# A change to a kernel

A Trainium2 kernel in Tile. Each change is traced through the code before it is run; then its result is given, and at the end why.

## The inputs

The reference program's inputs, by name, type and shape:

~~~text
x: float32 [12500, 128]
src: int32 [212500]
dst: int32 [212500]
edge_weight: float32 [212500]
L0_gnn_W1: float32 [128, 128]
L0_gnn_att_src1: float32 [4, 32]
L0_gnn_att_dst1: float32 [4, 32]
L0_gnn_bias1: float32 [128]
L0_gnn_W2: float32 [128, 128]
L0_gnn_att_src2: float32 [4, 32]
L0_gnn_att_dst2: float32 [4, 32]
L0_gnn_bias2: float32 [128]
L1_gnn_Wm: float32 [257, 128]
L1_gnn_bm: float32 [128]
L1_gnn_W1: float32 [256, 128]
L1_gnn_b1: float32 [128]
L1_gnn_W2: float32 [128, 128]
L1_gnn_b2: float32 [128]
~~~

## The kernel

This version passes the check below.

~~~python
from contextlib import ExitStack
import numpy as np
import concourse.bass as bass
import concourse.tile as tile
from concourse import mybir
from concourse._compat import with_exitstack
from concourse.bass import ds
F32 = mybir.dt.float32
I32 = mybir.dt.int32
BF = mybir.dt.bfloat16
AF = mybir.ActivationFunctionType
ALU = mybir.AluOpType
PSUM = bass.MemoryType.PSUM
DRAM = bass.MemoryType.DRAM
P = 128
N = 12500
E = 212500
H = 4
C = 32
T = 16
S = T * P
Q = 2024
NW = -(-E // Q)
NT = -(-N // P) + 1
NPAD = NT * P
FRONT = P
EPAD = FRONT + E + S + 2 * T
TAIL = 20000
BIG = 1.0e30
ROW = P + 2 * H
GROUPS = [1, 2, 4, 8, 15, 15, 15, 15, 15, 15]
@with_exitstack
def body(ctx, tc, xT, xpad, src, dst, ew, W1, W1T, att, bias1, W2, W2T, bias2, Wm, bm, Wu, b1, Wo, b2, out):
    nc = tc.nc
    assert sum(GROUPS) == NW
    cst = ctx.enter_context(tc.tile_pool(name="cst", bufs=1))
    res = ctx.enter_context(tc.tile_pool(name="res", bufs=1))
    gp = ctx.enter_context(tc.tile_pool(name="gp", bufs=4))
    b2p = ctx.enter_context(tc.tile_pool(name="b2p", bufs=2))
    b3p = ctx.enter_context(tc.tile_pool(name="b3p", bufs=3))
    dp = ctx.enter_context(tc.tile_pool(name="dp", bufs=1, space=DRAM))
    ps = ctx.enter_context(tc.tile_pool(name="ps", bufs=2, space=PSUM))
    ps1 = ctx.enter_context(tc.tile_pool(name="ps1", bufs=1, space=PSUM))
    tab1 = dp.tile([NPAD, ROW], F32, name="tab1")
    tab2 = dp.tile([NPAD, ROW], F32, name="tab2")
    ytab = dp.tile([NPAD, P], F32, name="ytab")
    zctab = dp.tile([NPAD, 2 * P], F32, name="zctab")
    iota1 = cst.tile([P, P], F32, name="iota1")
    nc.gpsimd.iota(iota1, pattern=[[1, P]], base=1, channel_multiplier=0,
                   allow_small_or_imprecise_dtypes=True)
    pcol = cst.tile([P, 1], F32, name="pcol")
    nc.gpsimd.iota(pcol, pattern=[[0, 1]], base=1, channel_multiplier=1,
                   allow_small_or_imprecise_dtypes=True)
    qcol = cst.tile([P, 1], F32, name="qcol")
    nc.gpsimd.iota(qcol, pattern=[[0, 1]], base=0, channel_multiplier=Q,
                   allow_small_or_imprecise_dtypes=True)
    ident = cst.tile([P, P], F32, name="ident")
    nc.vector.tensor_scalar(ident, iota1, pcol, None, op0=ALU.is_equal)
    iotab = cst.tile([P, P], BF, name="iotab")
    nc.vector.tensor_copy(iotab, iota1)
    identb = cst.tile([P, P], BF, name="identb")
    nc.vector.tensor_copy(identb, ident)
    ones = cst.tile([P, 1], F32, name="ones")
    nc.vector.memset(ones, 1.0)
    zrow = cst.tile([P, 2 * P], F32, name="zrow")
    nc.vector.memset(zrow, 0.0)
    for k in range(2):
        rows = slice(NPAD - (k + 1) * P, NPAD - k * P)
        nc.scalar.dma_start(tab2[rows, :], zrow[:, :ROW])
        nc.scalar.dma_start(ytab[rows, :], zrow[:, :P])
        nc.scalar.dma_start(zctab[rows, :], zrow)
    look = cst.tile([NW, P + 1], I32, name="look")
    nc.sync.dma_start(look, bass.AP(tensor=dst.tensor, offset=dst.offset + FRONT - P,
                                    ap=[[Q, NW], [1, P + 1]]))
    nz = cst.tile([NW, 1], F32, name="nz")
    nc.vector.tensor_scalar(nz, pcol[:NW], 1.0, None, op0=ALU.is_gt)
    nwf = cst.tile([NW, 1], F32, name="nwf")
    nc.vector.tensor_tensor(nwf, look[:, P:P + 1], nz, op=ALU.mult)
    same = cst.tile([NW, P], F32, name="same")
    nc.vector.tensor_tensor(same, look[:, :P], look[:, P:P + 1].to_broadcast([NW, P]), op=ALU.is_equal)
    delta = cst.tile([NW, 1], F32, name="delta")
    nc.vector.tensor_reduce(delta, same, axis=mybir.AxisListType.X, op=ALU.add)
    wreg = cst.tile([NW, 2], I32, name="wreg")
    nc.vector.tensor_copy(wreg[:, 0:1], nwf)
    nc.vector.tensor_tensor(wreg[:, 1:2], qcol[:NW], delta, op=ALU.subtract)
    nwm1 = cst.tile([NW, 1], F32, name="nwm1")
    nc.vector.tensor_scalar(nwm1, nwf, -1.0, None, op0=ALU.add)
    pnb = ps1.tile([P, 512], F32, name="pnb", tag="acc")
    nc.tensor.matmul(pnb[:, :NW], nwm1.to_broadcast([NW, P]), ident[:NW, :NW], start=True, stop=True)
    nbc = cst.tile([P, NW], F32, name="nbc")
    nc.vector.tensor_copy(nbc, pnb[:, :NW])
    def reg(w, i, lo, hi, after):
        if w == 0:
            return 0
        with ExitStack() as st:
            if after is not None:
                st.enter_context(tc.issue_after(after.ins))
            return nc.sync.value_load(wreg[w:w + 1, i:i + 1], min_val=lo, max_val=hi)
    stored = []
    fetched = []
    def node_reg(w):
        return reg(w, 0, 0, N - 1, stored[-2] if len(stored) > 1 else None)
    def base_reg(w):
        return reg(w, 1, w * Q - P, w * Q, fetched[-3] if len(fetched) > 2 else None)
    def wtile(name, ap, shape):
        t = cst.tile(shape, F32, name=name)
        nc.scalar.dma_start(t, ap)
        return t
    w1e = cst.tile([P, ROW], F32, name="w1e")
    nc.scalar.dma_start(w1e[:, :P], W1)
    w2e = cst.tile([P, ROW], F32, name="w2e")
    nc.scalar.dma_start(w2e[:, :P], W2)
    w1t = wtile("w1t", W1T, [P, P])
    w2t = wtile("w2t", W2T, [P, P])
    attc = wtile("attc", att.rearrange("k p -> p k"), [P, 4])
    bmask = cst.tile([P, H], F32, name="bmask")
    nc.vector.memset(bmask, 0.0)
    for h in range(H):
        nc.vector.memset(bmask[h * C:(h + 1) * C, h:h + 1], 1.0)
    for wt, we, k in ((w1t, w1e, 0), (w2t, w2e, 2)):
        amat = cst.tile([P, 2, H], F32, name=f"amat{k}")
        for i in range(2):
            nc.vector.tensor_scalar(amat[:, i, :], bmask, attc[:, k + i:k + i + 1], None, op0=ALU.mult)
        pa = ps1.tile([P, 512], F32, name="pa", tag="fin")
        nc.tensor.matmul(pa[:, :2 * H], wt, amat.rearrange("p a h -> p (a h)"), start=True, stop=True)
        nc.vector.tensor_copy(we[:, P:], pa[:, :2 * H])
    def brow(name, ap, n=P):
        t = cst.tile([P, n], F32, name=name)
        nc.scalar.dma_start(t, bass.AP(tensor=ap.tensor, offset=ap.offset, ap=[[0, P], [1, n]]))
        return t
    CH = 11
    KT = NT // CH
    for ci in range(CH):
        xc = b2p.tile([P, KT * P], F32, name="xc")
        nc.sync.dma_start(xc, xT[:, ci * KT * P:(ci + 1) * KT * P])
        st = b2p.tile([P, KT, ROW], F32, name="st")
        for g in range(0, KT, 3):
            m = min(3, KT - g)
            pt = ps.tile([P, 512], F32, name="pt", tag="rt")
            for k in range(m):
                nc.tensor.matmul(pt[:, k * ROW:(k + 1) * ROW], xc[:, (g + k) * P:(g + k + 1) * P], w1e,
                                 start=True, stop=True)
            if (g // 3) % 2 == 0:
                nc.scalar.activation(st[:, g:g + m, :].rearrange("p k r -> p (k r)"), pt[:, :m * ROW], AF.Copy)
            else:
                nc.vector.tensor_copy(st[:, g:g + m, :].rearrange("p k r -> p (k r)"), pt[:, :m * ROW])
        nc.sync.dma_start(tab1[ci * KT * P:(ci + 1) * KT * P, :].rearrange("(k p) r -> p k r", p=P), st)
    bias1b = brow("bias1b", bias1)
    bias2b = brow("bias2b", bias2)
    bmb = brow("bmb", bm)
    b2b = brow("b2b", b2)
    wwb = brow("wwb", Wm[2 * P:2 * P + 1, :])
    wsd = cst.tile([P, 2, P], F32, name="wsd")
    nc.scalar.dma_start(wsd[:, 0, :], Wm[P:2 * P, :])
    nc.scalar.dma_start(wsd[:, 1, :], Wm[0:P, :])
    wu = cst.tile([P, 2, P], F32, name="wu")
    nc.scalar.dma_start(wu, Wu.rearrange("(k p) f -> p k f", p=P))
    wo = wtile("wo", Wo, [P, P])
    b1c = wtile("b1c", b1.rearrange("(p o) -> p o", o=1), [P, 1])
    srcs = res.tile([P, NW, T], I32, name="srcs")
    ews = res.tile([P, NW, T], F32, name="ews")
    dl1 = res.tile([P, NW, T], F32, name="dl1")
    dle = res.tile([P, NW, T], F32, name="dle")
    neg = res.tile([P, NW, T], F32, name="neg")
    isend = res.tile([P, NW, T], F32, name="isend")
    leadn = res.tile([P, NW, T], F32, name="leadn")
    neg64 = res.tile([P, NW, H, T], F32, name="neg64")
    dlc = res.tile([P, NW], F32, name="dlc")
    def prep(w0, k):
        d18 = b2p.tile([P, max(GROUPS), T + 2], I32, name="d18")
        for i in range(k):
            r = base_reg(w0 + i)
            nc.sync.dma_start(srcs[:, w0 + i, :], bass.AP(
                tensor=src.tensor, offset=src.offset + FRONT + r, ap=[[T, P], [1, T]]))
            nc.sync.dma_start(d18[:, i, :], bass.AP(
                tensor=dst.tensor, offset=dst.offset + FRONT - 1 + r, ap=[[T, P], [1, T + 2]]))
            fetched.append(nc.sync.dma_start(ews[:, w0 + i, :], bass.AP(
                tensor=ew.tensor, offset=ew.offset + FRONT + r, ap=[[T, P], [1, T]])))
        d = d18[:, :k]
        cur, prv, nxt = d[:, :, 1:T + 1], d[:, :, 0:T], d[:, :, 2:T + 2]
        ws = slice(w0, w0 + k)
        shp = [P, k, T]
        nc.vector.tensor_tensor(dl1[:, ws], cur, nbc[:, ws, None].to_broadcast(shp), op=ALU.subtract)
        nc.vector.tensor_tensor(isend[:, ws], cur, nxt, op=ALU.not_equal)
        nc.vector.tensor_tensor(dle[:, ws], dl1[:, ws], isend[:, ws], op=ALU.mult)
        nc.vector.tensor_tensor(neg[:, ws], cur, prv, op=ALU.is_equal)
        nc.vector.tensor_scalar(neg[:, ws], neg[:, ws], -1.0, BIG, op0=ALU.add, op1=ALU.mult)
        nc.vector.memset(neg[:, ws, 0:1], -BIG)
        lead = b2p.tile([P, max(GROUPS), T], F32, name="lead")[:, :k]
        nc.vector.tensor_tensor(lead, cur, d[:, :, 0:1].to_broadcast(shp), op=ALU.is_equal)
        nc.vector.tensor_scalar(leadn[:, ws], lead, -1.0, BIG, op0=ALU.add, op1=ALU.mult)
        for h in range(H):
            nc.scalar.activation(neg64[:, ws, h, :], neg[:, ws], AF.Copy)
        u = b2p.tile([P, max(GROUPS)], F32, name="u")[:, :k]
        nc.vector.scalar_tensor_tensor(u, isend[:, ws, T - 1], -1.0, lead[:, :, T - 1],
                                       op0=ALU.add, op1=ALU.mult)
        nc.vector.scalar_tensor_tensor(u, u, 1.0, lead[:, :, 0], op0=ALU.add, op1=ALU.mult)
        nc.vector.tensor_tensor(dlc[:, ws], u, dl1[:, ws, 0], op=ALU.mult)
    csm = []
    csl = []
    for i in range(2):
        t = cst.tile([H, P + 1], F32, name=f"csm{i}")
        nc.vector.memset(t[:, 0:1], -BIG)
        csm.append(t)
        t = cst.tile([P, P + 1], F32, name=f"csl{i}")
        nc.vector.memset(t[:, 0:1], -BIG)
        csl.append(t)
    def gather(g, table, w, n):
        for t in range(T):
            nc.gpsimd.indirect_dma_start(
                out=g[:, t, :n], out_offset=None, in_=table,
                in_offset=bass.IndirectOffsetOnAxis(ap=srcs[:, w, t:t + 1], axis=0))
    def split(parts, x, shape):
        rest = b2p.tile(shape, F32, name="rest", tag=f"rest{shape[1]}")
        nc.vector.tensor_copy(parts[0], x)
        nc.vector.tensor_tensor(rest, x, parts[0], op=ALU.subtract)
        nc.vector.tensor_copy(parts[1], rest)
        nc.vector.tensor_tensor(parts[2], rest, parts[1], op=ALU.subtract)
    def onehot(name, labels, k, dtype=F32):
        r = b2p.tile([P, k, P], dtype, name=name, tag=name)
        nc.vector.tensor_tensor(r, iota1[:, None, :].to_broadcast([P, k, P]),
                                labels.to_broadcast([P, k, P]), op=ALU.is_equal)
        return r
    def rstd_of(var):
        lv = b2p.tile([P, 1], F32, name="lv")
        nc.vector.tensor_scalar(lv, var, 1e-5, None, op0=ALU.add)
        ln = b2p.tile([P, 1], F32, name="ln")
        nc.scalar.activation(ln, lv, AF.Ln)
        r0 = b2p.tile([P, 1], F32, name="r0")
        nc.scalar.activation(r0, ln, AF.Exp, scale=-0.5)
        a = b2p.tile([P, 1], F32, name="nr")
        nc.vector.tensor_tensor(a, r0, r0, op=ALU.mult)
        nc.vector.scalar_tensor_tensor(a, a, -0.5, lv, op0=ALU.mult, op1=ALU.mult)
        nc.vector.scalar_tensor_tensor(a, a, 1.5, r0, op0=ALU.add, op1=ALU.mult)
        return a
    def layernorm(o, r):
        st6 = b2p.tile([P, 6], F32, name="st6")
        nc.vector.bn_stats(st6, r)
        mv = b2p.tile([P, 2], F32, name="mv")
        nc.vector.bn_aggr(mv, st6)
        rs = rstd_of(mv[:, 1:2])
        nc.vector.tensor_scalar(o, r, mv[:, 0:1], rs, op0=ALU.subtract, op1=ALU.mult)
    def transposed(x, name, func=AF.Copy):
        pt = ps1.tile([P, 512], F32, name="p" + name, tag="fin")
        nc.tensor.transpose(pt[:, :P], x, ident)
        o = b2p.tile([P, P], F32, name=name)
        nc.scalar.activation(o, pt[:, :P], func)
        return o
    def gat(layer, w, table, biasb):
        g = gp.tile([P, T, ROW], F32, name="g")
        gather(g, table, w, ROW)
        nr = node_reg(w)
        hn = b3p.tile([P, ROW], F32, name="hn")
        nc.sync.dma_start(hn, table[ds(nr, P), :])
        rb = onehot("rb", dl1[:, w, :, None], T, BF)
        rt = b2p.tile([P, T, P], BF, name="rt")
        for q in range(0, T, 8):
            pt = ps.tile([P, 8, P], BF, name="ptr", tag="rt")
            for t in range(8):
                nc.tensor.transpose(pt[:, t, :], rb[:, q + t, :], identb)
            nc.scalar.activation(rt[:, q:q + 8, :].rearrange("p t e -> p (t e)"),
                                 pt.rearrange("p t e -> p (t e)"), AF.Copy)
        r = b2p.tile([P, T, P], F32, name="r")
        nc.scalar.activation(r.rearrange("p t e -> p (t e)"), rb.rearrange("p t e -> p (t e)"), AF.Copy)
        ad3 = b2p.tile([P, 3, H], BF, name="ad3")
        split([ad3[:, k, :] for k in range(3)], hn[:, P + H:P + 2 * H], [P, H])
        z0 = b2p.tile([P, H], F32, name="z0")
        nc.vector.tensor_tensor(z0, hn[:, P:P + H], hn[:, P + H:P + 2 * H], op=ALU.add)
        es = b2p.tile([P, H], F32, name="es")
        nc.vector.scalar_tensor_tensor(es, z0, 0.2, z0, op0=ALU.mult, op1=ALU.max)
        p1 = ps.tile([P, T, 3 * H], F32, name="p1", tag="pe")
        for t in range(T):
            nc.tensor.matmul(p1[:, t, :], rt[:, t, :], ad3.rearrange("p k h -> p (k h)"), start=True, stop=True)
        z = b2p.tile([P, H, T], F32, name="z")
        nc.vector.tensor_reduce(z.rearrange("p h t -> p t h"), p1.rearrange("p t (k h) -> p t h k", k=3),
                                axis=mybir.AxisListType.X, op=ALU.add)
        nc.vector.tensor_tensor(z, z, g[:, :, P:P + H].rearrange("p t h -> p h t"), op=ALU.add)
        e = b2p.tile([P, H, T], F32, name="e")
        zf, ef = z.rearrange("p h t -> p (h t)"), e.rearrange("p h t -> p (h t)")
        nc.vector.scalar_tensor_tensor(ef, zf, 0.2, zf, op0=ALU.mult, op1=ALU.max)
        f = b2p.tile([P, H, T], F32, name="f")
        nc.vector.tensor_tensor_scan(f.rearrange("p h t -> p (h t)"),
                                     neg64[:, w].rearrange("p h t -> p (h t)"), ef, -BIG,
                                     op0=ALU.add, op1=ALU.max)
        sm = ps.tile([P, 4, P], F32, name="sm", tag="sm")
        nc.tensor.transpose(sm[:H, 0, :], leadn[:, w, T - 1:T].to_broadcast([P, H]), ident)
        pas = b2p.tile([H, P], F32, name="pas")
        nc.scalar.activation(pas, sm[:H, 0, :], AF.Copy)
        nc.tensor.transpose(sm[:H, 1, :], f[:, :, T - 1], ident)
        cs = csm[w % 2]
        nc.vector.tensor_tensor_scan(cs[:, 1:], pas, sm[:H, 1, :], -BIG, op0=ALU.add, op1=ALU.max)
        nc.tensor.transpose(sm[:, 2, :H], cs[:, :P], ident[:H, :H])
        t1 = b2p.tile([P, H, T], F32, name="t1")
        nc.vector.tensor_tensor(t1, sm[:, 2, :H, None].to_broadcast([P, H, T]),
                                leadn[:, w, None, :].to_broadcast([P, H, T]), op=ALU.add)
        nc.vector.tensor_tensor(t1, t1, f, op=ALU.max)
        nc.vector.tensor_tensor(t1, t1, isend[:, w, None, :].to_broadcast([P, H, T]), op=ALU.mult)
        fe = b2p.tile([P, T, 3 * H + 1], BF, name="fe")
        split([fe[:, :, k * H:(k + 1) * H].rearrange("p t h -> p h t") for k in range(3)], t1, [P, H, T])
        nc.scalar.activation(fe[:, :, 3 * H], isend[:, w], AF.Copy)
        for t in range(T):
            nc.tensor.matmul(sm[:, 3, :3 * H + 1], rb[:, t, :], fe[:, t, :], start=(t == 0), stop=(t == T - 1),
                             skip_group_check=True)
        hb = b2p.tile([P, 1], F32, name="hb")
        nc.vector.tensor_scalar(hb, sm[:, 3, 3 * H:3 * H + 1], -1.0, BIG, op0=ALU.add, op1=ALU.mult)
        mx = b2p.tile([P, H], F32, name="mx")
        nc.vector.tensor_reduce(mx, sm[:, 3, :3 * H].rearrange("p (k h) -> p h k", k=3),
                                axis=mybir.AxisListType.X, op=ALU.add)
        nc.vector.scalar_tensor_tensor(mx, mx, hb, es, op0=ALU.add, op1=ALU.max)
        mx3 = b2p.tile([P, 3, H], BF, name="mx3")
        split([mx3[:, k, :] for k in range(3)], mx, [P, H])
        p2 = ps.tile([P, T, 3 * H], F32, name="p2", tag="pe")
        for t in range(T):
            nc.tensor.matmul(p2[:, t, :], rt[:, t, :], mx3.rearrange("p k h -> p (k h)"), start=True, stop=True)
        p2v = b2p.tile([P, H, T], F32, name="p2v")
        nc.vector.tensor_reduce(p2v.rearrange("p h t -> p t h"), p2.rearrange("p t (k h) -> p t h k", k=3),
                                axis=mybir.AxisListType.X, op=ALU.add)
        d = b2p.tile([P, H, T], F32, name="d")
        nc.vector.tensor_tensor(d, e, p2v, op=ALU.min)
        nc.vector.tensor_tensor(d, d, p2v, op=ALU.subtract)
        nc.scalar.activation(g[:, :, P:P + H], d.rearrange("p h t -> p t h"), AF.Exp)
        gh = g[:, :, :P].rearrange("p t (h c) -> p t h c", h=H)
        nc.vector.tensor_tensor(gh, gh, g[:, :, P:P + H, None].to_broadcast([P, T, H, C]), op=ALU.mult)
        acc = ps1.tile([P, 512], F32, name="acc", tag="acc")
        for t in range(T):
            nc.tensor.matmul(acc[:, :P + H], r[:, t, :], g[:, t, :P + H], start=(t == 0), stop=(t == T - 1))
        wself = b2p.tile([P, H], F32, name="wself")
        nc.vector.tensor_tensor(wself, es, mx, op=ALU.subtract)
        nc.scalar.activation(wself, wself, AF.Exp)
        den = b2p.tile([P, H], F32, name="den")
        nc.vector.scalar_tensor_tensor(den, acc[:, P:P + H], 1e-16, wself, op0=ALU.add, op1=ALU.add)
        nc.vector.reciprocal(den, den)
        o = b2p.tile([P, P], F32, name="o")
        oh = o.rearrange("p (h c) -> p h c", h=H)
        nc.vector.tensor_tensor(oh, hn[:, :P].rearrange("p (h c) -> p h c", h=H),
                                wself[:, :, None].to_broadcast([P, H, C]), op=ALU.mult)
        nc.vector.tensor_tensor(o, acc[:, :P], o, op=ALU.add)
        nc.vector.tensor_tensor(oh, oh, den[:, :, None].to_broadcast([P, H, C]), op=ALU.mult)
        nc.vector.tensor_tensor(o, o, biasb, op=ALU.add)
        pf = None
        if layer == 1:
            ot = transposed(o, "ot", AF.Relu)
            pf = ps1.tile([P, 512], F32, name="pf", tag="fin")
            nc.tensor.matmul(pf[:, :ROW], ot, w2e, start=True, stop=True)
            row = b2p.tile([P, ROW], F32, name="row")
            nc.scalar.activation(row, pf[:, :ROW], AF.Copy)
            stored.append(nc.sync.dma_start(tab2[ds(nr, P), :], row))
        else:
            xn = b2p.tile([P, P], F32, name="xn")
            nc.sync.dma_start(xn, xpad[ds(nr, P), :])
            nc.vector.scalar_tensor_tensor(o, o, 0.0, xn, op0=ALU.max, op1=ALU.add)
            zc = b2p.tile([P, 2, P], F32, name="zc")
            layernorm(zc[:, 0, :], o)
            zt = transposed(zc[:, 0, :], "zt")
            pf = ps1.tile([P, 512], F32, name="pf", tag="fin")
            nc.tensor.matmul(pf[:, :2 * P], zt, wsd.rearrange("p k f -> p (k f)"), start=True, stop=True)
            yr = b2p.tile([P, P], F32, name="yr")
            nc.scalar.activation(yr, pf[:, :P], AF.Copy)
            nc.vector.tensor_tensor(zc[:, 1, :], pf[:, P:2 * P], bmb, op=ALU.add)
            nc.sync.dma_start(ytab[ds(nr, P), :], yr)
            stored.append(nc.sync.dma_start(zctab[ds(nr, P), :], zc.rearrange("p k f -> p (k f)")))
    def sage(w):
        g = gp.tile([P, T, ROW], F32, name="g")
        gather(g, ytab, w, P)
        nr = node_reg(w)
        nc.vector.memset(g[:, :, P:P + 1], 1.0)
        zc = b3p.tile([P, 2, P], F32, name="zcl")
        nc.sync.dma_start(zc.rearrange("p k f -> p (k f)"), zctab[ds(nr, P), :])
        re = onehot("r", dle[:, w, :, None], T)
        rc = onehot("rc", dlc[:, w:w + 1, None], 1)
        pm = ps.tile([P, 4, P], F32, name="pm", tag="rt")
        nc.tensor.matmul(pm[:, 0, :], leadn[:, w, T - 1:T].to_broadcast([P, P]), ident, start=True, stop=True)
        pas = b2p.tile([P, P], F32, name="pasl")
        nc.scalar.activation(pas, pm[:, 0, :], AF.Copy)
        zt = transposed(zc[:, 0, :], "ztl")
        for t in range(T):
            nc.vector.scalar_tensor_tensor(g[:, t, :P], wwb, ews[:, w, t:t + 1], g[:, t, :P],
                                           op0=ALU.mult, op1=ALU.add)
            if t:
                nc.vector.scalar_tensor_tensor(g[:, t, :P], g[:, t - 1, :P], neg[:, w, t:t + 1], g[:, t, :P],
                                               op0=ALU.add, op1=ALU.max)
        acc = ps1.tile([P, 512], F32, name="acc", tag="acc")
        for t in range(T):
            nc.tensor.matmul(acc[:, :P + 1], re[:, t, :], g[:, t, :P + 1], start=(t == 0), stop=(t == T - 1))
        pc = ps.tile([P, 4, P], F32, name="pc", tag="sm")
        nc.tensor.transpose(pc[:, 0, :], g[:, T - 1, :P], ident)
        cs = csl[w % 2]
        nc.vector.tensor_tensor_scan(cs[:, 1:], pas, pc[:, 0, :], -BIG, op0=ALU.add, op1=ALU.max)
        nc.tensor.transpose(pc[:, 1, :], cs[:, :P], ident)
        ci = b2p.tile([P, P], F32, name="ci")
        nc.scalar.activation(ci, pc[:, 1, :], AF.Copy)
        nc.tensor.matmul(pc[:, 2, :], rc[:, 0, :], ci, start=True, stop=True)
        pk = ps.tile([P, T, 3 * H], F32, name="pk", tag="pe")
        pkf = pk.rearrange("p t h -> p (t h)")
        nc.tensor.matmul(pkf[:, 0:1], rc[:, 0, :], ones, start=True, stop=True)
        hb = b2p.tile([P, 2], F32, name="hbl")
        nc.vector.tensor_scalar(hb[:, 0:1], pkf[:, 0:1], -1.0, BIG, op0=ALU.add, op1=ALU.mult)
        nc.vector.tensor_copy(hb[:, 1:2], acc[:, P:P + 1])
        a = b2p.tile([P, P], F32, name="a")
        nc.scalar.activation(a, acc[:, :P], AF.Copy)
        nc.vector.scalar_tensor_tensor(a, pc[:, 2, :], hb[:, 0:1], a, op0=ALU.add, op1=ALU.max)
        nc.vector.scalar_tensor_tensor(a, zc[:, 1, :], hb[:, 1:2], a, op0=ALU.mult, op1=ALU.add)
        at = transposed(a, "at")
        ph = ps1.tile([P, 512], F32, name="ph", tag="fin")
        nc.tensor.matmul(ph[:, :P], wu[:, 0, :], zt, start=True, stop=False)
        nc.tensor.matmul(ph[:, :P], wu[:, 1, :], at, start=False, stop=True)
        ht = b2p.tile([P, P], F32, name="ht")
        nc.scalar.activation(ht, ph[:, :P], AF.Relu, bias=b1c)
        po = ps1.tile([P, 512], F32, name="po", tag="fin")
        nc.tensor.matmul(po[:, :P], ht, wo, start=True, stop=True)
        rr = b2p.tile([P, P], F32, name="rr")
        nc.vector.tensor_tensor(rr, po[:, :P], b2b, op=ALU.add)
        nc.vector.tensor_tensor(rr, rr, zc[:, 0, :], op=ALU.add)
        layernorm(rr, rr)
        stored.append(nc.sync.dma_start(out[ds(nr, P), :], rr))
    w0 = 0
    starts = []
    for k in GROUPS:
        starts.append((w0, k))
        w0 += k
    prep(*starts[0])
    prep(*starts[1])
    for gi, (w0, k) in enumerate(starts):
        if gi + 2 < len(starts):
            prep(*starts[gi + 2])
        for w in range(w0, w0 + k):
            gat(1, w, tab1, bias1b)
    for w in range(NW):
        gat(2, w, tab2, bias2b)
    for w in range(NW):
        sage(w)
def kernel(x, src, dst, edge_weight, L0_gnn_W1, L0_gnn_att_src1, L0_gnn_att_dst1, L0_gnn_bias1, L0_gnn_W2,
           L0_gnn_att_src2, L0_gnn_att_dst2, L0_gnn_bias2, L1_gnn_Wm, L1_gnn_bm, L1_gnn_W1, L1_gnn_b1,
           L1_gnn_W2, L1_gnn_b2):
    import concourse.bacc as bacc
    from concourse.bass_utils import run_bass_kernel_spmd
    x, src, dst, edge_weight = (np.asarray(a) for a in (x, src, dst, edge_weight))
    def padded(a, fill_front, fill_tail):
        f = np.full((FRONT,), fill_front, a.dtype)
        t = np.full((EPAD - FRONT - E,), fill_tail, a.dtype)
        return np.concatenate([f, a, t])
    xp = np.concatenate([x, np.zeros((NPAD - N, P), x.dtype)])
    arrays = {
        "xT": np.ascontiguousarray(xp.T),
        "xpad": xp,
        "src": padded(src, 0, 0),
        "dst": padded(dst, -1, TAIL),
        "ew": padded(edge_weight, 0, 0),
        "W1": np.asarray(L0_gnn_W1),
        "W1T": np.ascontiguousarray(np.asarray(L0_gnn_W1).T),
        "att": np.stack([np.asarray(a).reshape(P) for a in
                         (L0_gnn_att_src1, L0_gnn_att_dst1, L0_gnn_att_src2, L0_gnn_att_dst2)]),
        "bias1": np.asarray(L0_gnn_bias1),
        "W2": np.asarray(L0_gnn_W2),
        "W2T": np.ascontiguousarray(np.asarray(L0_gnn_W2).T),
        "bias2": np.asarray(L0_gnn_bias2),
        "Wm": np.asarray(L1_gnn_Wm),
        "bm": np.asarray(L1_gnn_bm),
        "Wu": np.asarray(L1_gnn_W1),
        "b1": np.asarray(L1_gnn_b1),
        "Wo": np.asarray(L1_gnn_W2),
        "b2": np.asarray(L1_gnn_b2),
    }
    nc = bacc.Bacc("TRN2", target_bir_lowering=False, num_devices=1)
    feed, args = {}, {}
    for name, a in arrays.items():
        feed[f"in_{name}_dram"] = a
        args[name] = nc.dram_tensor(f"in_{name}_dram", a.shape, mybir.dt.from_np(a.dtype),
                                    kind="ExternalInput").ap()
    args["out"] = nc.dram_tensor("out_dram", (NPAD, P), F32, kind="ExternalOutput").ap()
    with tile.TileContext(nc) as tc:
        body(tc, **args)
    r = run_bass_kernel_spmd(nc, [feed], core_ids=[0])
    return r.results[0]["out_dram"][:N]
~~~

## The check

Each version is built for the chip and then run in the instruction-level simulator with its race detector on. The run must end, and the outputs must be finite and agree with the reference within bounds. A version can fail by a data race, a semaphore race, a deadlock, NaN or inf, wrong values, a read of memory that it has not written, or a refusal by the build. The simulator fills memory that was never written with NaN and refuses most reads of bytes that still belong to an earlier tile. Tile gives a tile its slot at its first write; tiles of one tag take their slots in the order in which the code first writes them, while other ready work may be reordered; a deadlock over slots is found when the kernel is built.

## Change 1, to the kernel above

~~~diff
--- before.py
+++ after.py
@@ -37,7 +37,7 @@
     res = ctx.enter_context(tc.tile_pool(name="res", bufs=1))
     gp = ctx.enter_context(tc.tile_pool(name="gp", bufs=4))
     b2p = ctx.enter_context(tc.tile_pool(name="b2p", bufs=2))
-    b3p = ctx.enter_context(tc.tile_pool(name="b3p", bufs=3))
+    b3p = ctx.enter_context(tc.tile_pool(name="b3p", bufs=4))
     dp = ctx.enter_context(tc.tile_pool(name="dp", bufs=1, space=DRAM))
     ps = ctx.enter_context(tc.tile_pool(name="ps", bufs=2, space=PSUM))
     ps1 = ctx.enter_context(tc.tile_pool(name="ps1", bufs=1, space=PSUM))
@@ -222,17 +222,18 @@
                                 labels.to_broadcast([P, k, P]), op=ALU.is_equal)
         return r
     def rstd_of(var):
-        lv = b2p.tile([P, 1], F32, name="lv")
-        nc.vector.tensor_scalar(lv, var, 1e-5, None, op0=ALU.add)
-        ln = b2p.tile([P, 1], F32, name="ln")
-        nc.scalar.activation(ln, lv, AF.Ln)
-        r0 = b2p.tile([P, 1], F32, name="r0")
-        nc.scalar.activation(r0, ln, AF.Exp, scale=-0.5)
+        v = b2p.tile([P, 1], F32, name="v")
+        nc.vector.tensor_scalar(v, var, 1e-5, None, op0=ALU.add)
+        y = b2p.tile([P, 1], F32, name="y")
+        yi = y.bitcast(I32)
+        nc.vector.tensor_scalar(yi, v.bitcast(I32), 1, None, op0=ALU.logical_shift_right)
+        nc.vector.tensor_scalar(yi, yi, -1.0, float(0x5F3759DF), op0=ALU.mult, op1=ALU.add)
         a = b2p.tile([P, 1], F32, name="nr")
-        nc.vector.tensor_tensor(a, r0, r0, op=ALU.mult)
-        nc.vector.scalar_tensor_tensor(a, a, -0.5, lv, op0=ALU.mult, op1=ALU.mult)
-        nc.vector.scalar_tensor_tensor(a, a, 1.5, r0, op0=ALU.add, op1=ALU.mult)
-        return a
+        for _ in range(3):
+            nc.vector.scalar_tensor_tensor(a, y, y, v, op0=ALU.mult, op1=ALU.mult)
+            nc.vector.tensor_scalar(a, a, -0.5, 1.5, op0=ALU.mult, op1=ALU.add)
+            nc.vector.tensor_tensor(y, y, a, op=ALU.mult)
+        return y
     def layernorm(o, r):
         st6 = b2p.tile([P, 6], F32, name="st6")
         nc.vector.bn_stats(st6, r)
@@ -246,12 +247,30 @@
         o = b2p.tile([P, P], F32, name=name)
         nc.scalar.activation(o, pt[:, :P], func)
         return o
-    def gat(layer, w, table, biasb):
-        g = gp.tile([P, T, ROW], F32, name="g")
-        gather(g, table, w, ROW)
+    def run(fetch, stages, before=lambda w: None):
+        got, live = [], []
+        for i in range(NW + 4):
+            if i < NW:
+                got.append(fetch(i))
+            if 2 <= i < NW + 2:
+                before(i - 2)
+                live.append(stages(i - 2, got[i - 2]))
+            for gen in live[::-1]:
+                if next(gen, live) is live:
+                    live.remove(gen)
+    def own(layer, w, table):
         nr = node_reg(w)
         hn = b3p.tile([P, ROW], F32, name="hn")
         nc.sync.dma_start(hn, table[ds(nr, P), :])
+        xn = None
+        if layer == 2:
+            xn = b3p.tile([P, P], F32, name="xn")
+            nc.sync.dma_start(xn, xpad[ds(nr, P), :])
+        return nr, hn, xn
+    def gat(layer, w, table, biasb, mine):
+        nr, hn, xn = mine
+        g = gp.tile([P, T, ROW], F32, name="g")
+        gather(g, table, w, ROW)
         rb = onehot("rb", dl1[:, w, :, None], T, BF)
         rt = b2p.tile([P, T, P], BF, name="rt")
         for q in range(0, T, 8):
@@ -271,6 +290,7 @@
         p1 = ps.tile([P, T, 3 * H], F32, name="p1", tag="pe")
         for t in range(T):
             nc.tensor.matmul(p1[:, t, :], rt[:, t, :], ad3.rearrange("p k h -> p (k h)"), start=True, stop=True)
+        yield
         z = b2p.tile([P, H, T], F32, name="z")
         nc.vector.tensor_reduce(z.rearrange("p h t -> p t h"), p1.rearrange("p t (k h) -> p t h k", k=3),
                                 axis=mybir.AxisListType.X, op=ALU.add)
@@ -324,6 +344,7 @@
         acc = ps1.tile([P, 512], F32, name="acc", tag="acc")
         for t in range(T):
             nc.tensor.matmul(acc[:, :P + H], r[:, t, :], g[:, t, :P + H], start=(t == 0), stop=(t == T - 1))
+        yield
         wself = b2p.tile([P, H], F32, name="wself")
         nc.vector.tensor_tensor(wself, es, mx, op=ALU.subtract)
         nc.scalar.activation(wself, wself, AF.Exp)
@@ -346,8 +367,6 @@
             nc.scalar.activation(row, pf[:, :ROW], AF.Copy)
             stored.append(nc.sync.dma_start(tab2[ds(nr, P), :], row))
         else:
-            xn = b2p.tile([P, P], F32, name="xn")
-            nc.sync.dma_start(xn, xpad[ds(nr, P), :])
             nc.vector.scalar_tensor_tensor(o, o, 0.0, xn, op0=ALU.max, op1=ALU.add)
             zc = b2p.tile([P, 2, P], F32, name="zc")
             layernorm(zc[:, 0, :], o)
@@ -359,13 +378,16 @@
             nc.vector.tensor_tensor(zc[:, 1, :], pf[:, P:2 * P], bmb, op=ALU.add)
             nc.sync.dma_start(ytab[ds(nr, P), :], yr)
             stored.append(nc.sync.dma_start(zctab[ds(nr, P), :], zc.rearrange("p k f -> p (k f)")))
-    def sage(w):
+    def own_z(w):
+        nr = node_reg(w)
+        zc = b3p.tile([P, 2, P], F32, name="zcl")
+        nc.sync.dma_start(zc.rearrange("p k f -> p (k f)"), zctab[ds(nr, P), :])
+        return nr, zc
+    def sage(w, mine):
+        nr, zc = mine
         g = gp.tile([P, T, ROW], F32, name="g")
         gather(g, ytab, w, P)
-        nr = node_reg(w)
         nc.vector.memset(g[:, :, P:P + 1], 1.0)
-        zc = b3p.tile([P, 2, P], F32, name="zcl")
-        nc.sync.dma_start(zc.rearrange("p k f -> p (k f)"), zctab[ds(nr, P), :])
         re = onehot("r", dle[:, w, :, None], T)
         rc = onehot("rc", dlc[:, w:w + 1, None], 1)
         pm = ps.tile([P, 4, P], F32, name="pm", tag="rt")
@@ -373,6 +395,7 @@
         pas = b2p.tile([P, P], F32, name="pasl")
         nc.scalar.activation(pas, pm[:, 0, :], AF.Copy)
         zt = transposed(zc[:, 0, :], "ztl")
+        yield
         for t in range(T):
             nc.vector.scalar_tensor_tensor(g[:, t, :P], wwb, ews[:, w, t:t + 1], g[:, t, :P],
                                            op0=ALU.mult, op1=ALU.add)
@@ -393,6 +416,7 @@
         pk = ps.tile([P, T, 3 * H], F32, name="pk", tag="pe")
         pkf = pk.rearrange("p t h -> p (t h)")
         nc.tensor.matmul(pkf[:, 0:1], rc[:, 0, :], ones, start=True, stop=True)
+        yield
         hb = b2p.tile([P, 2], F32, name="hbl")
         nc.vector.tensor_scalar(hb[:, 0:1], pkf[:, 0:1], -1.0, BIG, op0=ALU.add, op1=ALU.mult)
         nc.vector.tensor_copy(hb[:, 1:2], acc[:, P:P + 1])
@@ -420,15 +444,13 @@
         w0 += k
     prep(*starts[0])
     prep(*starts[1])
-    for gi, (w0, k) in enumerate(starts):
-        if gi + 2 < len(starts):
-            prep(*starts[gi + 2])
-        for w in range(w0, w0 + k):
-            gat(1, w, tab1, bias1b)
-    for w in range(NW):
-        gat(2, w, tab2, bias2b)
-    for w in range(NW):
-        sage(w)
+    first = {w0: gi for gi, (w0, _) in enumerate(starts)}
+    def more(w):
+        if w in first and first[w] + 2 < len(starts):
+            prep(*starts[first[w] + 2])
+    run(lambda w: own(1, w, tab1), lambda w, mine: gat(1, w, tab1, bias1b, mine), more)
+    run(lambda w: own(2, w, tab2), lambda w, mine: gat(2, w, tab2, bias2b, mine))
+    run(own_z, sage)
 def kernel(x, src, dst, edge_weight, L0_gnn_W1, L0_gnn_att_src1, L0_gnn_att_dst1, L0_gnn_bias1, L0_gnn_W2,
            L0_gnn_att_src2, L0_gnn_att_dst2, L0_gnn_bias2, L1_gnn_Wm, L1_gnn_bm, L1_gnn_W1, L1_gnn_b1,
            L1_gnn_W2, L1_gnn_b2):
~~~

### Trace

1. The hunks, in order.
 - `b3p` goes from 3 to 4 bufs. It holds tags hn, zcl and now xn.
 - `rstd_of`: the Ln/Exp seed becomes an integer-shift seed with three Newton rounds on VectorE. Tags lv, ln and r0 go; v and y come; nr stays.
 - New `run`: `fetch(i)`, then `before`, then every live generator advanced one stage, newest first.
 - New `own`: node register, hn, and in layer 2 xn.
 - `gat` is cut by two yields, after the p1 matmuls and after the acc matmuls. xn leaves `b2p`.
 - New `own_z`: register and zcl. `sage` is cut by yields after `zt` and after the pk matmul.
 - The driver loops become three `run` calls; `more(w)` keeps prep on its schedule.

2. Space, in bytes per partition, small tiles rounded up to 32.
 - res: 7 x 6720 + 26880 + 448 = 74368. gp: 4 x 8704 = 34816.
 - b2p per buffer: xc 4608, st 4896, d18/lead/u 2112, rest 256, rb and rt 8192, r 8192, rc 512, norm scalars 160, four transposed outputs 2048, nine small tiles 288, six [H,T] tiles 1536, pas and fe 928, o/row/yr/zc 2592, five sage rows 2560. That is 38880, twice 77760.
 - b3p: 4 x (544 + 1024 + 512) = 8320. cst: about 13888.
 - Sum: 209152. The Trainium skill's SBUF page gives about 208 KiB usable, 212992. It fits with some 3.8 KB left. PSUM pools are unchanged.

3. `rstd_of`. `v.bitcast(I32)` is shifted right by 1; the skill's page on raw-bit mode says logical shifts are exact on the lane. `yi * -1.0 + float(0x5F3759DF)` runs in fp32, so the seed rounds to about 2^6 in 2^30, a relative error of order 1e-5, which three Newton rounds absorb. Each round computes y·y·v, then -0.5·+1.5, then times y, the right recurrence. v is written before both reads; y is fully written through `yi` before its fp32 reads. `layernorm(rr, rr)` reads mean and rstd before overwriting. Values hold.

4. `run` by hand. At i=0 and 1, only fetches. i=2: fetch(2), gen 0 stage 0. i=3: fetch(3), gen 1 stage 0, gen 0 stage 1. i=4: fetch(4), gen 2 stage 0, gen 1 stage 1, gen 0 stage 2, and gen 0 returns the sentinel `live` and is removed. Iterating over the copy `live[::-1]` makes the removal safe. Last trip i=NW+3=108: gen 104 runs stage 2. All 105 windows finish, stores in window order, so the overlapping rows of tab2, ytab and zctab end with the same last writer.

5. Does prep still precede its users? prep covers windows 0..2 up front; `before(0)` adds 3..6, `before(1)` 7..14, `before(3)` 15..29. Each comes before stage 0 of those windows. `own` needs only wreg. Closed by `before(i - 2)` standing ahead of `stages(i - 2, ...)`.

6. Registers. `fetch(i)` sees stores up to window i-5, so `stored[-2]` is window i-6 and about six node registers are live instead of two. All are ordered behind earlier stores, so no cycle. The Trainium skill does not say how many registers there are; six is modest.

7. Is hn with 4 slots enough? hn(4) is fetched at i=4 before stage 2 of window 0 reads hn(0): five overlap in code order. hn(4) can wait while window 0's stage 2 proceeds: `wself`, `den` and `o` need es(0), mx(0), acc(0) and hn(0), none of which needs hn(4). Only a stall. xn(4) waits for xn(0), read by `scalar_tensor_tensor(o, o, 0.0, xn, ...)` in stage 2 of window 0, after a fin transpose in no way tied to xn(4). A stall too.

8. Slots in `gat` at i=4, code order S0(2), S1(1), S2(0).
 - es(2) needs es(0), read by `wself` in S2(0), which depends on mx(0) from i=3: stall only.
 - rb, rt and r of window 2 need those of window 0, last read in S1(0) at i=3: free.
 - acc(1), one buffer, needs acc(0) read out by S2(0): `den` and `o` use tags that only stage 2 writes. Stall only.
 - "pe" order is p1(2), p2(1); p1(1) is released by the z reduce, which needs no later "pe" tile. "fin" is touched only in stage 2 here.
 So `gat` has no cycle.

9. Slots in `sage`. Tiles that cross stages: g, re, rc and pasl die in stage 1. zcl dies in stage 2, with 4 slots and the same stall as hn. acc, pc and pk die in stage 2. What of zt? It is written in stage 0 by `zt = transposed(zc[:, 0, :], "ztl")` and read in stage 2 by `nc.tensor.matmul(ph[:, :P], wu[:, 0, :], zt, start=True, stop=False)`. It lives in `b2p`, two slots, across three stages.

10. Does that wait close on itself? At i=4, zt(0) and zt(1) fill both slots.
 - S0(2) comes first in code: `nc.tensor.transpose(pt[:, :P], x, ident)` writes a tile of tag "fin" in `ps1`, which has one buffer. Its reader is `nc.scalar.activation(o, pt[:, :P], func)`, whose output zt(2) needs a slot.
 - That slot opens only when zt(0) is released, by the ph matmul in S2(0).
 - S2(0) is later in code: `at = transposed(a, "at")` and then ph, both of tag "fin". Same-tag tiles are first written in code order, so both follow pztl(2), and with one buffer they need pztl(2) released.
 - pztl(2) is released only by the activation that waits for zt(0).
 The chain is zt(2) → zt(0) released → ph(0) → fin free → pztl(2) read → zt(2): a cycle. Reordering other ready work does not break it, since the tag order and the single fin buffer hold both ends. If the default tag were the variable `o` instead of the name, zt and at would share two slots, which is tighter still.

11. Did the old order have it? There zt(w) was consumed by ph(w) before window w+1 wrote its zt, so the fin tiles of a window drained one after another. The newest-first order with a two-iteration life creates the cycle at window 2 of `sage`, independently of timing.

12. Weighing. Space, rstd arithmetic, prep order, and the hn, es and acc stalls close. The fin/ztl cycle is certain on every schedule and should be met at build, while slots are allotted, before any simulated value exists. The forecast is a deadlock in the third `run`.

Verdict before the run: it deadlocks (chance of passing: 4 in 100).

### Result

The version deadlocked.

~~~text
DeadlockException: Deadlock detected!
Tile zcl_52014 (needed by I-52015, InstDMACopy from kernel.py::384) is waiting for a slot of tag 'zcl' (without tag= or offset=, a tile's tag is its name) of pool 'b3p' (bufs=4); all of that tag's slots are held by zcl_51789, zcl_51800, zcl_51811, zcl_51884.
Tile ztl_52076 (needed by I-52077, InstActivation from kernel.py::248) is waiting for a slot of tag 'ztl' (without tag= or offset=, a tile's tag is its name) of pool 'b2p' (bufs=2); all of that tag's slots are held by ztl_51873, ztl_51946.
Tile pat_52142 (needed by I-52143, InstMatmult from kernel.py::246) is waiting for a slot of tag 'fin' of pool 'ps1' (bufs=1); all of that tag's slots are held by pztl_52074.
Tile acc_52453 (needed by I-52454, InstMatmult from kernel.py::407) is waiting for a slot of tag 'acc' (without tag= or offset=, a tile's tag is its name) of pool 'ps1' (bufs=1); all of that tag's slots are held by acc_52281.
Tile a_52482 (needed by I-52483, InstActivation from kernel.py::424) is waiting for a slot of tag 'a' (without tag= or offset=, a tile's tag is its name) of pool 'b2p' (bufs=2); all of that tag's slots are held by a_52138, a_52310.
Tile r_52582 (needed by I-52583, InstTensorTensor from kernel.py::221) is waiting for a slot of tag 'r' (without tag= or offset=, a tile's tag is its name) of pool 'b2p' (bufs=2); all of that tag's slots are held by r_52238, r_52410.
Tile pasl_52760 (needed by I-52761, InstActivation from kernel.py::396) is waiting for a slot of tag 'pasl' (without tag= or offset=, a tile's tag is its name) of pool 'b2p' (bufs=2); all of that tag's slots are held by pasl_52416, pasl_52588.
Tile pm_53102 (needed by I-53103, InstMatmult from kernel.py::394) is waiting for a slot of tag 'rt' of pool 'ps' (bufs=2); all of that tag's slots are held by pm_52758, pm_52930.
[cut]
~~~

## Trying a fix

Steps 9 and 10 found this fault. ztl_52076 is window 2's zt, with ztl_51873 and ztl_51946 holding both slots; pztl_52074 holds the one fin slot that pat_52142 of window 0 needs. The repair must keep every fin tile of `sage` in stage 2; the message is cut.

~~~diff
--- before.py
+++ after.py
@@ -395,5 +395,4 @@
         pas = b2p.tile([P, P], F32, name="pasl")
         nc.scalar.activation(pas, pm[:, 0, :], AF.Copy)
-        zt = transposed(zc[:, 0, :], "ztl")
         yield
         for t in range(T):
@@ -425,4 +424,5 @@
         nc.vector.scalar_tensor_tensor(a, pc[:, 2, :], hb[:, 0:1], a, op0=ALU.add, op1=ALU.max)
         nc.vector.scalar_tensor_tensor(a, zc[:, 1, :], hb[:, 1:2], a, op0=ALU.mult, op1=ALU.add)
+        zt = transposed(zc[:, 0, :], "ztl")
         at = transposed(a, "at")
         ph = ps1.tile([P, 512], F32, name="ph", tag="fin")
~~~

pztl, pat, ph and po of one window now drain before the next window's pztl, and zt lives within one stage. zc already lives until stage 2, so no tile lives longer and the space total stays 209152. The acc, pc, pk and zcl waits each end in a stage 2 that needs none of the waiting tiles. What remains is what the deadlock hid: register count, races and the new reciprocal square root, none of which has yet been run. Chance of passing: 85 in 100.

The patched version passed the check.

The pass confirms that the cycle is gone and no further deadlock lay behind it; the patched version was not run on a chip. The patch cures the fault. It gives up having `zt` ready in stage 0, ahead of its use. "must keep every fin tile" is too strong: a third "ztl" slot would also cover its life from window w to w+2. The rest of the change stands, though no run tested a hunk alone.

## Why change 1 failed

The rule, from the check's text, is that tiles of one tag are first written in code order, so with one "fin" slot an old window's tile cannot pass a newer window's tile written earlier in the code.

The passing kernel has the same `transposed` and "fin" lines. There each `sage(w)` ran to its end before the next window's `ztl`, so `zt` never lived across that write.

On a chip. The build stops while the instructions are being ordered, so no program exists and nothing reaches a chip.

The trace in hindsight. The forecast was right, and step 10 decided it.

Step 6 says "All are ordered behind earlier stores". In the first run, fetches 0 to 5 see at most one store, so `stored[-2] if len(stored) > 1 else None` gives None; the first register with that edge is window 6's. Its "six is modest" was a guess about the register count, and the patched version's pass shows that the registers suffice.

Step 7 places the xn read "after a fin transpose". In layer 2 the xn `scalar_tensor_tensor` precedes `layernorm` and `transposed(zc[:, 0, :], "zt")`, the first "fin" use.

Step 10's aside on a default tag is settled: the message says a tile's tag is its name. The patched version's pass shows that the tiles fit and that the new `rstd_of` stays within the bounds; it does not test the exact sum of 209152.

To carry over. When a loop is split into interleaved stages, take each tile that lives across stages and list the tags its writer and its releasing stage share, those with one buffer first. Check in code order that the releasing stage of the old window takes the shared tag before the new window's writer does, or that the tile has slots enough for the writer not to wait, or that the shared tag keeps a slot free for the releasing stage while newer writers wait.
